# A change to a kernel

A Trainium2 kernel in Tile for eight cores. Each change is traced through the code before it is run; then its result is given, and at the end why.

## The inputs

From the reference program:

~~~python
kernel_name = 'mk_adaln_d1_jaxref_r4_e1c3d7'
~~~

The reference program's inputs, by name, type and shape, before any split over the cores:

~~~text
L0_attn_X: bfloat16 [4, 1024, 512]
L0_attn_Wq: bfloat16 [512, 512]
L0_attn_bq: bfloat16 [512]
L0_attn_Wk: bfloat16 [512, 512]
L0_attn_bk: bfloat16 [512]
L0_attn_Wv: bfloat16 [512, 512]
L0_attn_bv: bfloat16 [512]
L0_attn_Wo: bfloat16 [512, 512]
L0_attn_bo: bfloat16 [512]
L0_ffn_gate_w: bfloat16 [512, 64]
L0_ffn_bias: bfloat16 [64]
L0_ffn_w_gate: bfloat16 [64, 512, 192]
L0_ffn_w_up: bfloat16 [64, 512, 192]
L0_ffn_w_down: bfloat16 [64, 192, 512]
L0_ffn_ws_gate: bfloat16 [512, 192]
L0_ffn_ws_up: bfloat16 [512, 192]
L0_ffn_ws_down: bfloat16 [192, 512]
L0_c: bfloat16 [4, 512]
L0_wmod: bfloat16 [512, 3072]
~~~

## The kernel

This version passes the check below. Parts that the changes do not touch are left out, as marked.

~~~python
import numpy as np
import ml_dtypes
from concourse import mybir, bass
F32 = mybir.dt.float32
BF = mybir.dt.bfloat16
F16 = mybir.dt.float16
I32 = mybir.dt.int32
U32 = mybir.dt.uint32
ACT = mybir.ActivationFunctionType
OP = mybir.AluOpType
AX = mybir.AxisListType
GRP = [list(range(8))]
ALL8 = ("core_a", "core_b", "hbm")
def input_shard_spec():
    return {
        "L0_attn_X": (("core_a", "core_b"), None, None),
        "L0_attn_Wq": ("hbm", None),
        "L0_attn_Wk": ("hbm", None),
        "L0_attn_Wv": ("hbm", None),
        "L0_attn_bq": ("hbm",),
        "L0_attn_bk": ("hbm",),
        "L0_attn_bv": ("hbm",),
# ... lines 23 to 26 left out
    }
def exchange(tc, out, in_, rearrange=None, repeat=None):
    with tc.collective(replica_groups=GRP, shared_outs=[out], sems=1) as cc:
        (recv,) = cc.sems
        n = cc.remote_dma_broadcast_einops(out, in_, remote_sem=recv, rearrange=rearrange, repeat=repeat)
        cc.wait_inc(recv, n, acquire=[out])
def kernel(tc, ins, outs):
# ... lines 34 to 39 left out
    def const(pool, name, arr, dt, eng=None):
        npdt = {F32: np.float32, BF: bfnp, F16: np.float16}[dt]
        t = nc.inline_tensor(np.ascontiguousarray(arr.astype(npdt)), name="c_" + name)
        s = pool.tile(list(arr.shape), dt, name=name)
        (eng or nc.sync).dma_start(s[:], t[:])
        return s
    import contextlib
    with contextlib.ExitStack() as st:
        keep = st.enter_context(tc.sbuf_pool(name="keep", bufs=1))
        ps = st.enter_context(tc.psum_pool(name="ps", bufs=2))
        dram = st.enter_context(tc.tile_pool(name="dram", bufs=1, space=bass.MemoryType.DRAM))
        def psm():
            return ps.tile([128, 512], F32, name="sm", bufs=3)
        modb = keep.tile([128, 4, 2048], F32, name="modb")
        x_all = keep.tile([128, 8, 512], BF, name="x_all")
        WoT = keep.tile([128, 4, 512], BF, name="WoT")
        o_all = [keep.tile([128, 8, 128], F16, name=f"o_all{h}") for h in range(2)]
# ... lines 57 to 61 left out
        mh = keep.tile([128, 8], F32, name="mh")
        nc.vector.memset(mh[:], -0.5)
        wz = p0.tile([128, 512], BF, name="wz")
        nc.vector.memset(wz[:], 0.0)
        dmy2 = p0.tile([128, 8], F32, name="dmy2")
        nc.scalar.activation(dmy2[:], mh[:], ACT.Exp)
        c_sb = p0.tile([4, 512], BF, name="c_sb")
        nc.sync.dma_start(c_sb[:], g["c"][:, :])
        qi = np.arange(128)
        NEG = -1e30
        cst = np.concatenate([np.eye(128), np.where(qi[None, :] > qi[:, None], NEG, 0.0), np.where(qi[:, None] > qi[None, :], NEG, 0.0)], axis=1)
        cb3 = const(keep, "cb3", cst, BF)
        ib, mS, mT = cb3[:, 0:128], cb3[:, 128:256], cb3[:, 256:384]
        x_sb = p0.tile([128, 8, 512], BF, name="x_sb")
        xr = g["X"][0].rearrange("(t p) d -> p t d", p=128)
        nc.sync.dma_start(x_sb[:, 0:2], xr[:, 0:2])
        wm = p0.tile([128, 4, 384], BF, name="wm")
# ... lines 79 to 82 left out
        for nm in ("Wk", "Wq", "Wv"):
            w_sb[nm] = p0.tile([128, 2, 512], BF, name=nm + "s")
            nc.sync.dma_start(w_sb[nm][:], g[nm][:, :].rearrange("(o p) d -> p o d", p=128))
        bqk = p0.tile([128, 2, 2], BF, name="bqk")
        with nc.allow_non_contiguous_dma(reason="bias columns"):
            nc.sync.dma_start(bqk[:, 0, :], g["bq"][:].rearrange("(o p) -> p o", p=128))
            nc.sync.dma_start(bqk[:, 1, :], g["bk"][:].rearrange("(o p) -> p o", p=128))
        if_ = keep.tile([128, 128], F32, name="if_")
        ih = keep.tile([128, 128], F16, name="ih")
        nc.gpsimd.tensor_copy(if_[:], ib)
        nc.gpsimd.tensor_copy(ih[:], ib)
        dmy = p0.tile([128, 8], F32, name="dmy")
        nc.gpsimd.memset(dmy[:], 1.0)
        nc.gpsimd.tensor_tensor(dmy[:], dmy[:], mh[:], OP.pow)
        warm = psm()
        for i in range(14):
            nc.tensor.matmul(warm[:], wz[:, 0:128], wz[:], start=True, stop=True)
        hp = contextlib.ExitStack()
        hp.enter_context(tc.high_priority())
        pt = ps.tile([128, 4, 4], BF, name="sm", bufs=3)
        for i in range(4):
            nc.tensor.transpose(pt[:, i, :], c_sb[:, i * 128:i * 128 + 128], ib[0:4, 0:4])
        cT = p0.tile([128, 16], F32, name="cT")
        nc.vector.tensor_copy(cT[:], pt[:].rearrange("p k b -> p (k b)"))
        e0 = p0.tile([128, 16], F32, name="e0")
        nc.scalar.activation(e0[:], cT[:], ACT.Exp, scale=-1.0)
        nc.vector.tensor_scalar(e0[:], e0[:], 1.0, None, op0=OP.add)
        nc.vector.reciprocal(e0[:], e0[:])
        nc.vector.tensor_tensor(e0[:], e0[:], cT[:], OP.mult)
        sT = p0.tile([128, 2, 16], BF, name="sT")
        nc.vector.tensor_copy(sT[:, 0], e0[:])
        nc.vector.tensor_tensor(sT[:, 1], e0[:], sT[:, 0], OP.subtract)
        pm = psm()
        for j in range(3):
            for i in range(8):
                nc.tensor.matmul(pm[:, j * 4:j * 4 + 4], wm[:, i % 4, j * 128:j * 128 + 128], sT[:, i // 4, (i % 4) * 4:(i % 4) * 4 + 4],
                                 start=i == 0, stop=i == 7, skip_group_check=True)
        mod_mine = p0.tile([128, 12], F32, name="mod_mine")
        nc.vector.tensor_copy(mod_mine[:], pm[:, 0:12])
        modT = p0.tile([128, 8, 12], F32, name="modT")
        exchange(tc, modT[:], mod_mine[:], repeat="R p f -> S p R f")
        mv = modT[:].rearrange("p r f -> p (r f)").rearrange("p (c b) -> p c b", b=4)
        sc1 = p0.tile([128, 8, 5], F32, name="sc1")
        nc.vector.memset(sc1[:], 0.0)
        nc.vector.tensor_copy(sc1[:, :, 0:4], mv[:, 0:8, :])
        scb = p0.tile([128, 8, 1], F32, name="scb")
        nc.vector.tensor_copy(scb[:], sc1[:, :, bass.ds(my_b, 1)])
        nc.vector.tensor_scalar(scb[:, 4:8, :], scb[:, 4:8, :], 1.0, None, op0=OP.add)
        sah = p0.tile([128, 4, 2], BF, name="sah")
        nc.vector.tensor_copy(sah[:, :, 0:1], scb[:, 0:4, :])
        nc.vector.tensor_tensor(sah[:, :, 1:2], scb[:, 0:4, :], sah[:, :, 0:1], OP.subtract)
        hp.close()
        wT = {}
        for nm in ("Wk", "Wq", "Wv"):
            wt = p0.tile([128, 4, 256], BF, name=nm + "T")
            pt = ps.tile([128, 4, 256], BF, name="sm", bufs=3)
            for k in range(4):
                for o in range(2):
                    nc.tensor.transpose(pt[:, k, o * 128:o * 128 + 128], w_sb[nm][:, o, k * 128:k * 128 + 128], ib)
            nc.scalar.copy(wt[:], pt[:])
            wT[nm] = wt
        st6 = p0.tile([128, 8, 6], F32, name="st6")
        mvr = p0.tile([128, 8, 2], F32, name="mvr")
        rstd = p0.tile([128, 8], F32, name="rstd")
        nmr = p0.tile([128, 8], F32, name="nmr")
        hhi = [p0.tile([128, 4, 512], F16, name=f"hhi{n}") for n in range(2)]
        hlo = [p0.tile([128, 4, 512], F16, name=f"hlo{n}") for n in range(2)]
        xn = [p0.tile([128, 512], F32, name="xn", bufs=8) for t in range(8)]
        for n in range(2):
# ... lines 152 to 155 left out
            nc.vector.tensor_scalar(rstd[:, ts], mvr[:, ts, 1], 1e-5, None, op0=OP.add)
            nc.gpsimd.tensor_tensor(rstd[:, ts], rstd[:, ts], mh[:, ts], OP.pow)
            nc.vector.scalar_tensor_tensor(nmr[:, ts], mvr[:, ts, 0], -1.0, rstd[:, ts], OP.mult, OP.mult)
            for t in range(4 * n, 4 * n + 4):
                if t % 2:
                    nc.vector.tensor_scalar(xn[t][:], x_sb[:, t, :], rstd[:, t:t + 1], nmr[:, t:t + 1], op0=OP.mult, op1=OP.add)
                else:
                    nc.scalar.activation(xn[t][:], x_sb[:, t, :], ACT.Identity, scale=rstd[:, t:t + 1], bias=nmr[:, t:t + 1])
            for k in range(4):
                pt = psm()
                for t in range(4):
                    nc.tensor.transpose(pt[:, t * 128:t * 128 + 128], xn[4 * n + t][:, k * 128:k * 128 + 128], if_[:])
                nc.scalar.activation(hhi[n][:, k, :], pt[:], ACT.Identity, scale=scb[:, 4 + k, :])
                nc.vector.scalar_tensor_tensor(hlo[n][:, k, :], pt[:], scb[:, 4 + k, :], hhi[n][:, k, :], OP.mult, OP.subtract)
        sc = float(32.0 ** -0.25)
        pb = psm()
        for qk, nm in ((0, "Wq"), (1, "Wk")):
            for o in range(2):
                for k in range(4):
                    nc.tensor.matmul(pb[:, (qk * 2 + o) * 2:(qk * 2 + o) * 2 + 2], wT[nm][:, k, o * 128:o * 128 + 128], sah[:, k, :], start=k == 0, stop=k == 3, skip_group_check=True)
        bqs = p0.tile([128, 2, 2], F32, name="bqs")
        nc.vector.tensor_reduce(bqs[:].rearrange("p a b -> p (a b)"), pb[:, 0:8].rearrange("p (a b) -> p a b", b=2), axis=AX.X, op=OP.add)
        nc.vector.tensor_tensor(bqs[:], bqs[:], bqk[:], OP.add)
        nc.vector.tensor_scalar(bqs[:], bqs[:], sc, None, op0=OP.mult)
        sar = p0.tile([128, 4, 2, 128], BF, name="sar")
        for k in range(4):
            nc.gpsimd.tensor_copy(sar[:, k], sah[:, k, :].unsqueeze(2).to_broadcast([128, 2, 128]))
        o_mine = [p1.tile([128, 8, 128], F16, name=f"o_mine{h}") for h in range(2)]
        QS = [p1.tile([97, 4, 1024], F16, name=f"QS{o}") for o in range(2)]
        KS = [p1.tile([97, 4, 1024], F16, name=f"KS{o}") for o in range(2)]
        qn = [p1.tile([128, 1024], F16, name=f"qn{o}") for o in range(2)]
        kn = [p1.tile([128, 1024], F16, name=f"kn{o}") for o in range(2)]
        V = p1.tile([128, 8, 8, 33], F16, name="V")
        ql = [p0.tile([128, 1024], F16, name=f"ql{i}") for i in range(4)]
        one_d = nc.inline_tensor(np.ones((1, 4096), np.float16), name="c_one")
        def proj(o, qk, n):
            nm, nat = (("Wq", qn), ("Wk", kn))[qk]
            pq = psm()
            for i in range(8):
                src = hhi[n] if i < 4 else hlo[n]
                nc.tensor.matmul(pq[:], wT[nm][:, i % 4, o * 128:o * 128 + 128], src[:, i % 4, :], start=i == 0, stop=i == 7)
            sl_ = slice(n * 512, n * 512 + 512)
            nc.scalar.activation(nat[o][:, sl_], pq[:], ACT.Identity, scale=sc, bias=bqs[:, qk, o:o + 1])
            q32 = w2.tile([128, 512], F32, name="q32")
            nc.scalar.activation(q32[:], pq[:], ACT.Identity, scale=sc, bias=bqs[:, qk, o:o + 1])
            nc.gpsimd.tensor_tensor(ql[o * 2 + qk][:, sl_], q32[:], nat[o][:, sl_], OP.subtract)
        def stack(o, qk):
            S, nat = ((QS, qn), (KS, kn))[qk]
            lo = ql[o * 2 + qk]
            dh = dram.tile([128, 1024], F16, name=f"dh{o}{qk}")
            dl = dram.tile([128, 1024], F16, name=f"dl{o}{qk}")
            nc.sync.dma_start(dh[:], nat[o][:])
            nc.sync.dma_start(dl[:], lo[:])
            for j, src in enumerate((dh, dl, dh) if qk == 0 else (dh, dh, dl)):
                nc.sync.dma_start(S[o][j * 32:j * 32 + 32, :, :], src[:].rearrange("(h p) f -> p h f", h=4))
        proj(0, 1, 0)
        proj(0, 0, 0)
        nc.gpsimd.memset(V[:, :, :, 32:33], 1.0)
        patx = contextlib.ExitStack()
        pa_ = patx.enter_context(tc.sbuf_pool(name="pat", bufs=2))
        CHB = [[(0, 512, 512)], [(1, 512, 512)], [(2, 512, 512)], [(3, 512, 512)], [(4, 512, 512)], [(5, 640, 384), (7, 896, 128)]]
        CHA = [[(0, 0, 512)], [(1, 128, 384), (3, 384, 128)], [(2, 256, 256), (6, 768, 256)]]
        def row_max(p, order):
            o, pr = p // 2, p % 2
            for qh in order:
                mx = pa_.tile([128, 2, 4, 2], F32, name=f"mxt{qh}")
                for i in range(4 * qh, 4 * qh + 4):
                    W = 128 * (i + 1)
                    for c0 in range(0, W, 512):
                        w = min(512, W - c0)
                        pp = ps.tile([128, 2, 512], F32, name="big", bufs=2)
                        for h in range(2):
                            r0 = 64 * pr + 32 * h
                            nc.tensor.matmul(pp[:, h, 0:w], qn[o][r0:r0 + 32, i * 128:i * 128 + 128], kn[o][r0:r0 + 32, c0:c0 + w], start=True, stop=True, skip_group_check=True)
                        if c0 + w == W:
                            for h in range(2):
                                nc.tensor.matmul(pp[:, h, w - 128:w], ib, mS, start=False, stop=True, skip_group_check=True)
                        nc.vector.tensor_reduce(mx[:, :, i % 4, c0 // 512], pp[:, :, 0:w], axis=AX.X, op=OP.max)
                        yield
                mneg = pa_.tile([128, 8], F32, name="mneg")
                if qh == 0:
                    nc.vector.tensor_scalar(mneg[:], mx[:].rearrange("p h i c -> p (h i) c")[:, :, 0], -1.0, None, op0=OP.mult)
                else:
                    nc.vector.tensor_reduce(mneg[:], mx[:].rearrange("p h i c -> p (h i) c"), axis=AX.X, op=OP.max, negate=True)
                pp = ps.tile([8, 128], F32, name="tr", bufs=1)
                nc.tensor.transpose(pp[0:8, 0:128], mneg[:], if_[:])
                mr = pa_.tile([8, 128], F16, name="mr")
                nc.scalar.copy(mr[:], pp[0:8, 0:128])
                for h in range(2):
                    nc.sync.dma_start(QS[o][96:97, 2 * pr + h, qh * 512:qh * 512 + 512], mr[4 * h:4 * h + 4, :])
                yield
        def soft(p):
            o, pr = p // 2, p % 2
            PTs = [pa_.tile([128, 9, 512], F16, name="PT", bufs=3) for _ in range(2)]
            loc = {}
            def chunk(hh, gi, grp):
                hd = 2 * pr + hh
                pp = psm()
                c0 = 0
                for j, q0, w in grp:
                    nc.tensor.matmul(pp[:, c0:c0 + w], KS[o][:, hd, j * 128:j * 128 + 128], QS[o][:, hd, q0:q0 + w],
                                     start=c0 == 0, stop=True, skip_group_check=True)
                    if q0 == j * 128:
                        nc.tensor.matmul(pp[:, c0:c0 + 128], ib, mT, start=False, stop=True, skip_group_check=True)
                    for q in range(q0, q0 + w, 128):
                        loc[(j, q // 128)] = (gi, c0 + q - q0)
                    c0 += w
                nc.scalar.activation(PTs[hh][:, gi, :], pp[:], ACT.Exp)
            for hh in range(2):
                for gi, grp in enumerate(CHB):
                    chunk(hh, gi, grp)
                    yield
            for hh in range(2):
                for gi, grp in enumerate(CHA):
                    chunk(hh, 6 + gi, grp)
                    yield
            for hh in range(2):
                po = psm()
                for i in range(8):
                    for j in range(i + 1):
                        gi, c0 = loc[(j, i)]
                        nc.tensor.matmul(po[:, i * 33:i * 33 + 33], PTs[hh][:, gi, c0:c0 + 128], V[:, j, p * 2 + hh, :], start=j == 0, stop=j == i, skip_group_check=True)
                    if i % 2:
                        yield
                ou = pa_.tile([128, 8, 33], F32, name="ou")
                nc.scalar.copy(ou[:].rearrange("p i d -> p (i d)"), po[:, 0:264])
                rc = pa_.tile([128, 8, 1], F32, name="rc")
                nc.vector.reciprocal(rc[:], ou[:, :, 32:33])
                c0 = pr * 64 + hh * 32
                nc.gpsimd.tensor_tensor(o_mine[o][:, :, c0:c0 + 32], ou[:, :, 0:32], rc[:].to_broadcast([128, 8, 32]), OP.mult)
        def weave(main, fill, r):
            acc = 0.0
            for _ in main:
                acc += r
                while acc >= 1.0:
                    acc -= 1.0
                    next(fill, None)
            for _ in fill:
                pass
        def vproj():
            pbv = psm()
            for i in range(8):
                nc.tensor.matmul(pbv[:, 0:256], sar[:, i % 4, i // 4, :], wT["Wv"][:, i % 4, :], start=i == 0, stop=i == 7)
            bv2 = p0.tile([128, 256], F32, name="bv2")
            nc.vector.tensor_tensor(bv2[:], pbv[:, 0:256], bv_b[:], OP.add)
            yield
            for t in range(8):
                pv = psm()
                for k in range(4):
                    nc.tensor.matmul(pv[:, 0:256], hhi[t // 4][:, k, (t % 4) * 128:(t % 4) * 128 + 128], wT["Wv"][:, k, :], start=k == 0, stop=k == 3)
                v32 = w2.tile([128, 256], F32, name="v32")
                nc.scalar.copy(v32[:], pv[:, 0:256])
                nc.gpsimd.tensor_tensor(V[:, t, :, 0:32], v32[:].rearrange("p (h d) -> p h d", h=8),
                                        bv2[:].rearrange("p (h d) -> p h d", h=8), OP.add)
                yield
        def fill0():
            proj(0, 1, 1)
            proj(0, 0, 1)
            yield
            stack(0, 1)
            stack(0, 0)
            yield from vproj()
            for n in range(2):
                proj(1, 1, n)
                yield
                proj(1, 0, n)
                yield
            stack(1, 1)
            stack(1, 0)
        for o in range(2):
            nc.sync.dma_start(KS[o][96:97, :, :], one_d[:])
        bv_b = p0.tile([128, 256], BF, name="bv_b")
        nc.sync.dma_start(bv_b[:], g["bv"][:].unsqueeze(0).to_broadcast([128, 256]))
        weave(row_max(0, (0, 1)), fill0(), 1.0)
        exchange(tc, x_all[:], x_sb[:], rearrange="R p S f -> S p R f")
        mf = p0.tile([128, 4, 4, 4], F32, name="mf")
        t0 = p0.tile([128, 4, 4], F32, name="t0")
        for j, sec in ((0, 2), (3, 5)):
            src = mv[:, sec * 4:sec * 4 + 4, :].rearrange("p k b -> p b k")
            nc.vector.tensor_scalar(t0[:], src, 0.0, 2.0, op0=OP.is_ge, op1=OP.mult)
            nc.vector.tensor_scalar(t0[:], t0[:], -1.0, None, op0=OP.add)
            nc.vector.tensor_tensor(mf[:, j], src, t0[:], OP.mult)
            nc.vector.scalar_tensor_tensor(mf[:, j], mf[:, j], 0.25, t0[:], OP.max, OP.mult)
        nc.vector.tensor_copy(mf[:, 1], mv[:, 12:16, :].rearrange("p k b -> p b k"))
        nc.vector.tensor_scalar(mf[:, 2], mv[:, 16:20, :].rearrange("p k b -> p b k"), 1.0, None, op0=OP.add)
        pf = psm()
        nc.tensor.transpose(pf[0:64, 0:128], mf[:].rearrange("p s b k -> p (s b k)"), if_[:])
        mfT = p0.tile([64, 128], F32, name="mfT")
        nc.scalar.copy(mfT[:], pf[0:64, 0:128])
        moddram = dram.tile([4, 4, 512], F32, name="moddram")
        nc.sync.dma_start(moddram[:].rearrange("s b f -> (s b f)").rearrange("(r f) -> r f", f=128), mfT[:])
        s0.close()
        pw = st.enter_context(tc.sbuf_pool(name="pw", bufs=1, side="right"))
        wg = pw.tile([128, 8, 4, 192], BF, name="wg")
        wu = pw.tile([128, 8, 4, 192], BF, name="wu")
        wd = pw.tile([96, 8, 2, 512], BF, name="wd")
        sg = pw.tile([128, 4, 192], BF, name="sg")
        su = pw.tile([128, 4, 192], BF, name="su")
        sd = pw.tile([96, 2, 512], BF, name="sd")
        def load_a():
            for s in range(4):
                nc.sync.dma_start(modb[:, :, s * 512:s * 512 + 512], moddram[s:s + 1, :, :].to_broadcast([128, 4, 512]))
        def load_b():
            for h in range(2):
                nc.sync.dma_start(wg[:, 4 * h:4 * h + 4], g["w_gate"][4 * h:4 * h + 4, :, :].rearrange("e (k p) f -> p e k f", p=128))
            nc.sync.dma_start(sg[:], g["ws_gate"][:, :].rearrange("(k p) f -> p k f", p=128))
            nc.sync.dma_start(su[:], g["ws_up"][:, :].rearrange("(k p) f -> p k f", p=128))
        def load_c():
            for h in range(2):
                nc.sync.dma_start(wu[:, 4 * h:4 * h + 4], g["w_up"][4 * h:4 * h + 4, :, :].rearrange("e (k p) f -> p e k f", p=128))
            nc.sync.dma_start(sd[:], g["ws_down"][:, :].rearrange("(k p) f -> p k f", p=96))
        def load_d():
            for h in range(2):
                nc.sync.dma_start(wd[:, 4 * h:4 * h + 4], g["w_down"][4 * h:4 * h + 4, :, :].rearrange("e (k p) f -> p e k f", p=96))
        tri = const(pw, "tri", np.where(qi[:, None] < qi[None, :], 1.0, 0.0), BF)
        ones = const(pw, "ones", np.ones((128, 128)), BF)
        a12 = const(pw, "a12", np.tile(np.arange(12) * 8.0, (128, 1)), F16)
        b8 = const(pw, "b8", np.tile(np.arange(8) * 1.0, (128, 1)), F16)
        ecol = const(pw, "ecol", np.tile(np.arange(8) + 1.0, (128, 1)), F32)
# ... lines 375 to 381 left out
        dbase = const(pw, "dbase", np.tile(7000.0 - 768.0 * np.arange(8), (128, 1)), F32)
        gw = keep.tile([128, 4, 64], BF, name="gw")
        bo_b = keep.tile([128, 512], BF, name="bo_b")
        eb_b = keep.tile([128, 64], BF, name="eb_b")
        wo_sb = patx.enter_context(tc.sbuf_pool(name="pat2", bufs=1)).tile([128, 4, 512], BF, name="wo_sb")
        def seq(*gs):
            for f in gs:
                r = f()
                if r is not None:
                    yield from r
        def prep_wo():
            nc.sync.dma_start(wo_sb[:], g["Wo"][:, :].rearrange("(o p) d -> p o d", p=128))
            nc.sync.dma_start(gw[:], g["gate_w"][:, :].rearrange("(k p) n -> p k n", p=128))
            nc.sync.dma_start(bo_b[:], g["bo"][:].unsqueeze(0).to_broadcast([128, 512]))
            nc.sync.dma_start(eb_b[:], g["bias"][:].unsqueeze(0).to_broadcast([128, 64]))
        def prep_wot():
            for kk in range(2):
                pt = ps.tile([128, 2, 512], BF, name="sm", bufs=3)
                for k in range(2):
                    for o in range(4):
                        nc.tensor.transpose(pt[:, k, o * 128:o * 128 + 128], wo_sb[:, o, (kk * 2 + k) * 128:(kk * 2 + k) * 128 + 128], ib)
                nc.scalar.copy(WoT[:, kk * 2:kk * 2 + 2, :], pt[:])
                yield
        weave(row_max(1, (1, 0)), seq(lambda: soft(0), prep_wo, load_a), 2.0)
        weave(row_max(2, (1, 0)), seq(lambda: soft(1), load_b), 2.0)
        exchange(tc, o_all[0][:], o_mine[0][:], rearrange="R p S f -> S p R f")
        weave(row_max(3, (1, 0)), seq(lambda: soft(2), load_c, prep_wot), 2.0)
        load_d()
        for _ in soft(3):
            pass
        exchange(tc, o_all[1][:], o_mine[1][:], rearrange="R p S f -> S p R f")
        patx.close()
        s1.close()
        with tc.sbuf_pool(name="ph2", bufs=1, reuse_waits="tile") as p2, tc.sbuf_pool(name="v2", bufs=2, reuse_waits="tile") as v2, contextlib.ExitStack() as st4:
            x1 = p2.tile([128, 4, 512], F32, name="x1")
            h2 = p2.tile([128, 4, 512], F16, name="h2")
            h2T = p2.tile([128, 4, 4, 128], F16, name="h2T")
            lg = p2.tile([128, 4, 64], F32, name="lg")
            st6b = p2.tile([128, 4, 6], F32, name="st6b")
            mv2 = p2.tile([128, 4, 2], F32, name="mv2")
            mh2 = p2.tile([128, 4], F32, name="mh2")
            nc.gpsimd.memset(mh2[:], -0.5)
            rs2 = p2.tile([128, 4], F32, name="rs2")
            for b in range(4):
                pt = ps.tile([128, 4, 128], F16, name="sm", bufs=3)
                for k in range(4):
                    nc.tensor.transpose(pt[:, k, :], o_all[k % 2][:, 2 * b + k // 2, :], ih[:])
                oT = v2.tile([128, 4, 128], F16, name="oT")
                nc.scalar.copy(oT[:], pt[:])
                pa = psm()
                for k in range(4):
                    nc.tensor.matmul(pa[:], oT[:, k, :], WoT[:, k, :], start=k == 0, stop=k == 3)
                t1 = v2.tile([128, 512], F32, name="t1")
                nc.vector.tensor_tensor(t1[:], pa[:], bo_b[:], OP.add)
                nc.vector.tensor_tensor(t1[:], t1[:], modb[:, b, 0:512], OP.mult)
                nc.vector.tensor_tensor(x1[:, b, :], t1[:], x_all[:, 2 * b, :], OP.add)
                nc.vector.bn_stats(st6b[:, b, :], x1[:, b, :])
                nc.vector.bn_aggr(mv2[:, b, :], st6b[:, b, :])
                nc.vector.tensor_scalar(rs2[:, b:b + 1], mv2[:, b, 1:2], 1e-5, None, op0=OP.add)
                nc.gpsimd.tensor_tensor(rs2[:, b:b + 1], rs2[:, b:b + 1], mh2[:, b:b + 1], OP.pow)
                hf = v2.tile([128, 512], F32, name="hf")
                nc.vector.tensor_scalar(hf[:], x1[:, b, :], mv2[:, b, 0:1], rs2[:, b:b + 1], op0=OP.subtract, op1=OP.mult)
                nc.vector.tensor_tensor(hf[:], hf[:], modb[:, b, 1024:1536], OP.mult)
                nc.vector.tensor_tensor(hf[:], hf[:], modb[:, b, 512:1024], OP.add)
                nc.scalar.copy(h2[:, b, :], hf[:])
                h2l = v2.tile([128, 512], F16, name="h2l")
                nc.gpsimd.tensor_tensor(h2l[:], hf[:], h2[:, b, :], OP.subtract)
                pt = ps.tile([128, 8, 128], F16, name="big", bufs=2)
                for k in range(4):
                    nc.tensor.transpose(pt[:, k, :], h2[:, b, k * 128:k * 128 + 128], ih[:])
                    nc.tensor.transpose(pt[:, 4 + k, :], h2l[:, k * 128:k * 128 + 128], ih[:])
                hlT = v2.tile([128, 4, 128], F16, name="hlT")
                nc.vector.tensor_copy(h2T[:, :, b, :], pt[:, 0:4, :])
                nc.scalar.copy(hlT[:], pt[:, 4:8, :])
                pl = psm()
                for i in range(8):
                    nc.tensor.matmul(pl[:, 0:64], (h2T[:, i, b, :] if i < 4 else hlT[:, i - 4, :]), gw[:, i % 4, :], start=i == 0, stop=i == 7)
                nc.vector.tensor_copy(lg[:, b, :], pl[:, 0:64])
            h2d = dram.tile([8, 128, 4, 512], F16, name="h2d")
            h2m = dram.tile([128, 4, 512], F16, name="h2m")
            nc.sync.dma_start(h2m[:], h2[:])
            exchange(tc, h2d[:].rearrange("r p b f -> (r p b f)"), h2m[:].rearrange("p b f -> (p b f)"), repeat="R c -> S (R c)")
            sgm = p2.tile([128, 4, 64], F32, name="sgm")
            nc.scalar.activation(sgm[:], lg[:], ACT.Exp, scale=-1.0)
            nc.vector.tensor_scalar(sgm[:], sgm[:], 1.0, None, op0=OP.add)
            nc.vector.reciprocal(sgm[:], sgm[:])
            sb_ = p2.tile([128, 4, 64], F32, name="sb_")
            nc.vector.tensor_tensor(sb_[:], sgm[:], eb_b[:].unsqueeze(1).to_broadcast([128, 4, 64]), OP.add)
            gsv = sb_[:].rearrange("p b (g e) -> p (b g) e", e=8)
            hi = gsv
            hi4 = p2.tile([128, 32, 4], F32, name="hi4")
            lo4 = p2.tile([128, 32, 4], F32, name="lo4")
# ... lines 474 to 476 left out
            while n > 1:
                n //= 2
                H2 = p2.tile([128, 32, n], F32, name=f"H{n}")
                L2 = p2.tile([128, 32, n], F32, name=f"L{n}")
                M2 = p2.tile([128, 32, n], F32, name=f"M{n}")
# ... lines 482 to 485 left out
                H, L = H2, L2
            gsc = p2.tile([128, 4, 8], F32, name="gsc")
            nc.vector.tensor_tensor(gsc[:], H[:].rearrange("p (b g) o -> p b (g o)", b=4), L[:].rearrange("p (b g) o -> p b (g o)", b=4), OP.add)
            g8 = p2.tile([128, 4, 8], F32, name="g8")
            pen = p2.tile([128, 4, 8], F32, name="pen")
# ... lines 491 to 494 left out
            tmp = p2.tile([128, 4, 64], F32, name="tmp")
            nc.vector.tensor_tensor(tmp[:].rearrange("p b (g e) -> p (b g) e", e=8), gsv,
                                    pen[:].rearrange("p b g -> p (b g)").unsqueeze(2).to_broadcast([128, 32, 8]), OP.add)
            t8 = p2.tile([128, 4, 8], F32, name="t8")
            for b in range(4):
                nc.vector.max(t8[:, b, :], tmp[:, b, :])
            sel = p2.tile([128, 4, 64], F32, name="sel")
            nc.vector.tensor_tensor(sel[:], tmp[:], t8[:, :, 5:6].to_broadcast([128, 4, 64]), OP.is_ge)
            nc.vector.tensor_tensor(sgm[:], sgm[:], sel[:], OP.mult)
            sm = p2.tile([128, 4], F32, name="smm")
# ... lines 505 to 508 left out
            wsend = p2.tile([128, 8, 4, 8], F32, name="wsend")
# ... lines 510 to 512 left out
            wrv = p2.tile([128, 8, 4, 8], F32, name="wrv")
            exchange(tc, wrv[:].rearrange("p c b e -> p c (b e)"), wsend[:].rearrange("p g b e -> p g (b e)"), rearrange="R p S f -> S p R f")
            codeR = p2.tile([128, 8, 4, 8], F32, name="codeR")
            idx = p2.tile([96, 8], U32, name="idx")
            wsl = p2.tile([96, 8], F32, name="wsl")
            with tc.sbuf_pool(name="ph3", bufs=1) as p3:
                msk = p3.tile([128, 8, 4, 8], BF, name="msk")
                wre = p3.tile([128, 8, 4, 8], F16, name="wre")
# ... lines 521 to 528 left out
                tot = p3.tile([128, 256], F32, name="tot")
                nc.vector.tensor_copy(tot[:], pp2[:, 0:256])
                cum = p3.tile([128, 256], F32, name="cum")
                nc.vector.tensor_tensor_scan(cum[:], rsts[:], tot[:], 0.0, OP.mult, OP.add)
                pos = p3.tile([128, 256], F32, name="pos")
                nc.vector.tensor_tensor(pos[:], cum[:], tot[:], OP.subtract)
                nc.vector.tensor_tensor(pos[:], pos[:], pp1[:, 0:256], OP.add)
                val = p3.tile([128, 256], F32, name="val")
                nc.vector.tensor_scalar(val[:], pos[:], 96.0, None, op0=OP.is_lt)
                nc.vector.tensor_tensor(val[:], val[:], mskf, OP.mult)
                posi = p3.tile([128, 256], I32, name="posi")
                nc.vector.tensor_copy(posi[:], pos[:])
                bmi = p3.tile([128, 256], I32, name="bmi")
                nc.vector.tensor_scalar(bmi[:], posi[:], 7, None, op0=OP.bitwise_and)
                bm = p3.tile([128, 256], F32, name="bm")
                nc.vector.tensor_copy(bm[:], bmi[:])
                a8 = p3.tile([128, 256], F32, name="a8")
                nc.vector.tensor_tensor(a8[:], pos[:], bm[:], OP.subtract)
                code = p3.tile([128, 8, 4, 8], F32, name="code")
                cd = p3.tile([128, 256], F32, name="cd")
# ... lines 549 to 556 left out
                av = p3.tile([128, 256], F32, name="av")
                nc.vector.scalar_tensor_tensor(av[:], a8[:], 1.0, val[:], OP.add, OP.mult)
                ah = p3.tile([128, 32, 8], F16, name="ah")
                nc.vector.tensor_scalar(ah[:].rearrange("p t e -> p e t"), av[:].rearrange("p (e t) -> p e t", e=8), -1.0, None, op0=OP.add)
                bh = p3.tile([128, 32, 8], F16, name="bh")
                nc.vector.tensor_copy(bh[:].rearrange("p t e -> p e t"), bm[:].rearrange("p (e t) -> p e t", e=8))
                oA = p3.tile([128, 32, 96], F16, name="oA")
                oB = p3.tile([128, 32, 64], F16, name="oB")
# ... lines 565 to 568 left out
                fld = p3.tile([128, 3, 4, 8, 8], F16, name="fld")
# ... lines 570 to 573 left out
                oBF = p3.tile([128, 3, 32, 64], F16, name="oBF")
# ... lines 575 to 580 left out
                pr = p3.tile([96, 3, 8, 8], F32, name="pr")
                nc.vector.tensor_tensor(pr[:].rearrange("p f e b -> p f e b"), px[0:96, 0:192].rearrange("p (f e b) -> p f e b", f=3, e=8),
                                        dmk[:].unsqueeze(1).unsqueeze(3).to_broadcast([96, 3, 8, 8]), OP.mult)
                slot = p3.tile([96, 3, 8], F32, name="slot")
                for f in range(3):
                    nc.vector.tensor_reduce(slot[:, f, :], pr[:, f].rearrange("p e b -> p b e"), axis=AX.X, op=OP.add)
                idf = p3.tile([96, 8], F32, name="idf")
                nc.vector.scalar_tensor_tensor(idf[:], slot[:, 1, :], 512.0, slot[:, 0, :], OP.mult, OP.add)
                nc.vector.tensor_copy(idx[:], idf[:])
                wsd = dram.tile([8, 8, 12], F32, name="wsd")
                with nc.allow_non_contiguous_dma(reason="slot weights"):
                    for e in range(8):
                        nc.scalar.dma_start(wsd[e].rearrange("b a -> a b"), slot[e * 12:e * 12 + 12, 2, :])
                    nc.scalar.dma_start(wsl[:], wsd[:].rearrange("e b a -> (b a) e"))
            p4 = st4.enter_context(tc.sbuf_pool(name="ph4", bufs=1, reuse_waits="tile"))
            v4 = st4.enter_context(tc.sbuf_pool(name="v4", bufs=2, reuse_waits="tile"))
            h2rows = h2d[:].rearrange("r p b f -> (r p b) f")
            XT = p4.tile([128, 4, 8, 96], F16, name="XT")
            for b in range(8):
                xb = v4.tile([96, 512], F16, name="xb", bufs=4)
                nc.gpsimd.indirect_dma_start(out=xb[:], out_offset=None, in_=h2rows, in_offset=bass.IndirectOffsetOnAxis(ap=idx[:, b:b + 1], axis=0), compute_op=OP.bypass)
                pt = ps.tile([128, 4, 128], F16, name="sm", bufs=3)
# ... lines 603 to 605 left out
            Y = p4.tile([96, 8, 512], BF, name="Y")
            for e in range(8):
                pg = ps.tile([96, 4, 128], F32, name="sm", bufs=3)
# ... lines 609 to 612 left out
                sl = v4.tile([96, 2, 96], F32, name="sl")
                nc.scalar.activation(sl[:], pg[:, 0:2, 0:96], ACT.Silu)
                ae = v4.tile([96, 2, 96], BF, name="ae")
# ... lines 616 to 620 left out
            Ym = dram.tile([96, 8, 512], BF, name="Ym")
            Yd = dram.tile([8, 96, 8, 512], BF, name="Yd")
            nc.sync.dma_start(Ym[:], Y[:])
            exchange(tc, Yd[:].rearrange("r p b f -> (r p b f)"), Ym[:].rearrange("p b f -> (p b f)"), repeat="R c -> S (R c)")
            sa_ = p4.tile([96, 2, 512], BF, name="sa_")
            for f in range(2):
                pgs = ps.tile([128, 1024], F32, name="big", bufs=2)
# ... lines 628 to 631 left out
                ss = v4.tile([96, 512], F32, name="ss")
                nc.scalar.activation(ss[:], pgs[0:96, 0:512], ACT.Silu)
                nc.vector.tensor_tensor(sa_[:, f, :], ss[:], pgs[0:96, 512:1024], OP.mult)
            kk_ = p4.tile([128, 4, 64], F32, name="kk_")
            pos_c = p4.tile([128, 8, 32], F32, name="pos_c")
            crv = codeR[:].rearrange("p d b e -> p d (b e)")
            nc.vector.tensor_scalar(pos_c[:], crv, 0.5, None, op0=OP.is_gt)
            key = p4.tile([128, 8, 32], F32, name="key")
# ... lines 640 to 642 left out
            k8 = p4.tile([128, 4, 8], F32, name="k8")
# ... lines 644 to 646 left out
            kidx = p4.tile([128, 4, 8], U32, name="kidx")
            nc.vector.tensor_copy(kidx[:], k8[:])
            Yrows = Yd[:].rearrange("r p b f -> (r p b) f")
            omine = p4.tile([128, 4, 512], BF, name="omine")
            for b in range(4):
                G = [v4.tile([128, 512], BF, name=f"G{k}", bufs=2) for k in range(6)]
# ... lines 653 to 661 left out
                t1 = v4.tile([128, 512], F32, name="t2")
                nc.vector.tensor_tensor(t1[:], po[:], modb[:, b, 1536:2048], OP.mult)
                nc.vector.tensor_tensor(omine[:, b, :], t1[:], x1[:, b, :], OP.add)
                oall = v4.tile([128, 8, 512], BF, name="oall")
# ... lines 666 to 669 left out
~~~

## The check

Each version is built for the chip and then run in the instruction-level simulator with its race detector on. The run must end, and the outputs must be finite and agree with the reference within bounds. A version can fail by a data race, a semaphore race, a deadlock, NaN or inf, wrong values, a read of memory that it has not written, or a refusal by the build. The simulator fills memory that was never written with NaN and refuses most reads of bytes that still belong to an earlier tile. Tile gives a tile its slot at its first write; tiles of one tag take their slots in the order in which the code first writes them, while other ready work may be reordered; a deadlock over slots is found when the kernel is built. The race detector takes semaphore waits and drains, with what follows from them, as order. Queue order serves between TensorE's matmuls and transposes, except in the row-tile case below; on another engine it does not order a compute instruction's write after an earlier compute instruction's read, whatever the distance. It also counts as data races, when nothing orders them, two engines on one PSUM bank and 32-partition quadrant, reads included; two matmuls from different row tiles of one tiling mode into one bank and quadrant; and two Pool instructions in which different Q7 cores both read or both write the same 16 partitions, the cores being counted from each operand's start partition. A wait on an engine's compute instruction covers its earlier compute instructions. Most reads of SBUF or PSUM bytes last written under another tensor's name are refused, padding included.

## Change 1, to the kernel above

~~~diff
--- before.py
+++ after.py
@@ -162,11 +162,13 @@
                 else:
                     nc.scalar.activation(xn[t][:], x_sb[:, t, :], ACT.Identity, scale=rstd[:, t:t + 1], bias=nmr[:, t:t + 1])
             for k in range(4):
-                pt = psm()
+                if k % 2 == 0:
+                    ptw = ps.tile([128, 2, 512], F32, name="big", bufs=2)
+                pt = ptw[:, k % 2, :]
                 for t in range(4):
                     nc.tensor.transpose(pt[:, t * 128:t * 128 + 128], xn[4 * n + t][:, k * 128:k * 128 + 128], if_[:])
-                nc.scalar.activation(hhi[n][:, k, :], pt[:], ACT.Identity, scale=scb[:, 4 + k, :])
-                nc.vector.scalar_tensor_tensor(hlo[n][:, k, :], pt[:], scb[:, 4 + k, :], hhi[n][:, k, :], OP.mult, OP.subtract)
+                nc.scalar.activation(hhi[n][:, k, :], pt, ACT.Identity, scale=scb[:, 4 + k, :])
+                nc.vector.scalar_tensor_tensor(hlo[n][:, k, :], pt, scb[:, 4 + k, :], hhi[n][:, k, :], OP.mult, OP.subtract)
         sc = float(32.0 ** -0.25)
         pb = psm()
         for qk, nm in ((0, "Wq"), (1, "Wk")):
@@ -231,7 +233,7 @@
                             for h in range(2):
                                 nc.tensor.matmul(pp[:, h, w - 128:w], ib, mS, start=False, stop=True, skip_group_check=True)
                         nc.vector.tensor_reduce(mx[:, :, i % 4, c0 // 512], pp[:, :, 0:w], axis=AX.X, op=OP.max)
-                        yield
+                        yield 0.07 + 2 * w / 960, mx[0:1, 0, i % 4, c0 // 512:c0 // 512 + 1]
                 mneg = pa_.tile([128, 8], F32, name="mneg")
                 if qh == 0:
                     nc.vector.tensor_scalar(mneg[:], mx[:].rearrange("p h i c -> p (h i) c")[:, :, 0], -1.0, None, op0=OP.mult)
@@ -242,33 +244,36 @@
                 mr = pa_.tile([8, 128], F16, name="mr")
                 nc.scalar.copy(mr[:], pp[0:8, 0:128])
                 for h in range(2):
-                    nc.sync.dma_start(QS[o][96:97, 2 * pr + h, qh * 512:qh * 512 + 512], mr[4 * h:4 * h + 4, :])
-                yield
+                    nc.scalar.dma_start(QS[o][96:97, 2 * pr + h, qh * 512:qh * 512 + 512], mr[4 * h:4 * h + 4, :])
         def soft(p):
             o, pr = p // 2, p % 2
-            PTs = [pa_.tile([128, 9, 512], F16, name="PT", bufs=3) for _ in range(2)]
+            PTs = [ppt.tile([128, 9, 512], F16, name="PT") for _ in range(2)]
             loc = {}
             def chunk(hh, gi, grp):
                 hd = 2 * pr + hh
                 pp = psm()
                 c0 = 0
+                diag = []
                 for j, q0, w in grp:
                     nc.tensor.matmul(pp[:, c0:c0 + w], KS[o][:, hd, j * 128:j * 128 + 128], QS[o][:, hd, q0:q0 + w],
                                      start=c0 == 0, stop=True, skip_group_check=True)
                     if q0 == j * 128:
-                        nc.tensor.matmul(pp[:, c0:c0 + 128], ib, mT, start=False, stop=True, skip_group_check=True)
+                        diag.append(c0)
                     for q in range(q0, q0 + w, 128):
                         loc[(j, q // 128)] = (gi, c0 + q - q0)
                     c0 += w
                 nc.scalar.activation(PTs[hh][:, gi, :], pp[:], ACT.Exp)
+                for c0 in diag:
+                    blk = PTs[hh][:, gi, c0:c0 + 128]
+                    nc.gpsimd.affine_select(blk, blk, [[1, 128]], OP.is_ge, 0.0, base=0, channel_multiplier=-1)
             for hh in range(2):
                 for gi, grp in enumerate(CHB):
                     chunk(hh, gi, grp)
-                    yield
+                    yield 0.3
             for hh in range(2):
                 for gi, grp in enumerate(CHA):
                     chunk(hh, 6 + gi, grp)
-                    yield
+                    yield 0.3
             for hh in range(2):
                 po = psm()
                 for i in range(8):
@@ -276,29 +281,36 @@
                         gi, c0 = loc[(j, i)]
                         nc.tensor.matmul(po[:, i * 33:i * 33 + 33], PTs[hh][:, gi, c0:c0 + 128], V[:, j, p * 2 + hh, :], start=j == 0, stop=j == i, skip_group_check=True)
                     if i % 2:
-                        yield
+                        yield (0.1, 0.2, 0.35, 0.45)[i // 2]
                 ou = pa_.tile([128, 8, 33], F32, name="ou")
                 nc.scalar.copy(ou[:].rearrange("p i d -> p (i d)"), po[:, 0:264])
                 rc = pa_.tile([128, 8, 1], F32, name="rc")
                 nc.vector.reciprocal(rc[:], ou[:, :, 32:33])
                 c0 = pr * 64 + hh * 32
                 nc.gpsimd.tensor_tensor(o_mine[o][:, :, c0:c0 + 32], ou[:, :, 0:32], rc[:].to_broadcast([128, 8, 32]), OP.mult)
-        def weave(main, fill, r):
-            acc = 0.0
-            for _ in main:
-                acc += r
-                while acc >= 1.0:
-                    acc -= 1.0
-                    next(fill, None)
-            for _ in fill:
-                pass
+        loads = []
+        def gated(src):
+            if loads:
+                dst, el, dr = loads.pop(0)
+                nc.gpsimd.tensor_copy(el, src)
+                nc.sync.dma_start(dst, dr)
+        def weave(main, fill, alpha):
+            budget = 0.0
+            for d, src in main:
+                gated(src)
+                budget += d * alpha
+                while budget > 0.0:
+                    c = next(fill, None)
+                    if c is None:
+                        return
+                    budget -= c
         def vproj():
             pbv = psm()
             for i in range(8):
                 nc.tensor.matmul(pbv[:, 0:256], sar[:, i % 4, i // 4, :], wT["Wv"][:, i % 4, :], start=i == 0, stop=i == 7)
             bv2 = p0.tile([128, 256], F32, name="bv2")
             nc.vector.tensor_tensor(bv2[:], pbv[:, 0:256], bv_b[:], OP.add)
-            yield
+            yield 1.0
             for t in range(8):
                 pv = psm()
                 for k in range(4):
@@ -307,26 +319,28 @@
                 nc.scalar.copy(v32[:], pv[:, 0:256])
                 nc.gpsimd.tensor_tensor(V[:, t, :, 0:32], v32[:].rearrange("p (h d) -> p h d", h=8),
                                         bv2[:].rearrange("p (h d) -> p h d", h=8), OP.add)
-                yield
+                yield 0.53
         def fill0():
             proj(0, 1, 1)
+            yield 0.1
             proj(0, 0, 1)
-            yield
+            yield 3.6
             stack(0, 1)
             stack(0, 0)
             yield from vproj()
             for n in range(2):
-                proj(1, 1, n)
-                yield
-                proj(1, 0, n)
-                yield
+                for qk in (1, 0):
+                    proj(1, qk, n)
+                    yield 2.1
             stack(1, 1)
             stack(1, 0)
+        def maxes():
+            for p in range(4):
+                yield from row_max(p, (0, 1) if p == 0 else (1, 0))
         for o in range(2):
             nc.sync.dma_start(KS[o][96:97, :, :], one_d[:])
         bv_b = p0.tile([128, 256], BF, name="bv_b")
         nc.sync.dma_start(bv_b[:], g["bv"][:].unsqueeze(0).to_broadcast([128, 256]))
-        weave(row_max(0, (0, 1)), fill0(), 1.0)
         exchange(tc, x_all[:], x_sb[:], rearrange="R p S f -> S p R f")
         mf = p0.tile([128, 4, 4, 4], F32, name="mf")
         t0 = p0.tile([128, 4, 4], F32, name="t0")
@@ -344,6 +358,11 @@
         nc.scalar.copy(mfT[:], pf[0:64, 0:128])
         moddram = dram.tile([4, 4, 512], F32, name="moddram")
         nc.sync.dma_start(moddram[:].rearrange("s b f -> (s b f)").rearrange("(r f) -> r f", f=128), mfT[:])
+        for sec in range(4):
+            for b in range(4):
+                loads.append((modb[:, b, sec * 512:sec * 512 + 512], modb[0:1, b, sec * 512:sec * 512 + 1], moddram[sec:sec + 1, b, :].to_broadcast([128, 512])))
+        main = maxes()
+        weave(main, fill0(), 0.8)
         s0.close()
         pw = st.enter_context(tc.sbuf_pool(name="pw", bufs=1, side="right"))
         wg = pw.tile([128, 8, 4, 192], BF, name="wg")
@@ -352,21 +371,15 @@
         sg = pw.tile([128, 4, 192], BF, name="sg")
         su = pw.tile([128, 4, 192], BF, name="su")
         sd = pw.tile([96, 2, 512], BF, name="sd")
-        def load_a():
-            for s in range(4):
-                nc.sync.dma_start(modb[:, :, s * 512:s * 512 + 512], moddram[s:s + 1, :, :].to_broadcast([128, 4, 512]))
-        def load_b():
-            for h in range(2):
-                nc.sync.dma_start(wg[:, 4 * h:4 * h + 4], g["w_gate"][4 * h:4 * h + 4, :, :].rearrange("e (k p) f -> p e k f", p=128))
-            nc.sync.dma_start(sg[:], g["ws_gate"][:, :].rearrange("(k p) f -> p k f", p=128))
-            nc.sync.dma_start(su[:], g["ws_up"][:, :].rearrange("(k p) f -> p k f", p=128))
-        def load_c():
-            for h in range(2):
-                nc.sync.dma_start(wu[:, 4 * h:4 * h + 4], g["w_up"][4 * h:4 * h + 4, :, :].rearrange("e (k p) f -> p e k f", p=128))
-            nc.sync.dma_start(sd[:], g["ws_down"][:, :].rearrange("(k p) f -> p k f", p=96))
-        def load_d():
-            for h in range(2):
-                nc.sync.dma_start(wd[:, 4 * h:4 * h + 4], g["w_down"][4 * h:4 * h + 4, :, :].rearrange("e (k p) f -> p e k f", p=96))
+        ppt = patx.enter_context(tc.sbuf_pool(name="ppt", bufs=4))
+        for t, nm in ((wg, "w_gate"), (wu, "w_up")):
+            for e in range(8):
+                loads.append((t[:, e], t[0:1, e, 0, 0:1], g[nm][e, :, :].rearrange("(k p) f -> p k f", p=128)))
+        loads.append((sg[:], sg[0:1, 0, 0:1], g["ws_gate"][:, :].rearrange("(k p) f -> p k f", p=128)))
+        loads.append((su[:], su[0:1, 0, 0:1], g["ws_up"][:, :].rearrange("(k p) f -> p k f", p=128)))
+        loads.append((sd[:], sd[0:1, 0, 0:1], g["ws_down"][:, :].rearrange("(k p) f -> p k f", p=96)))
+        for e in range(8):
+            loads.append((wd[:, e], wd[0:1, e, 0, 0:1], g["w_down"][e, :, :].rearrange("(k p) f -> p k f", p=96)))
         tri = const(pw, "tri", np.where(qi[:, None] < qi[None, :], 1.0, 0.0), BF)
         ones = const(pw, "ones", np.ones((128, 128)), BF)
         a12 = const(pw, "a12", np.tile(np.arange(12) * 8.0, (128, 1)), F16)
@@ -384,16 +397,10 @@
         bo_b = keep.tile([128, 512], BF, name="bo_b")
         eb_b = keep.tile([128, 64], BF, name="eb_b")
         wo_sb = patx.enter_context(tc.sbuf_pool(name="pat2", bufs=1)).tile([128, 4, 512], BF, name="wo_sb")
-        def seq(*gs):
-            for f in gs:
-                r = f()
-                if r is not None:
-                    yield from r
-        def prep_wo():
-            nc.sync.dma_start(wo_sb[:], g["Wo"][:, :].rearrange("(o p) d -> p o d", p=128))
-            nc.sync.dma_start(gw[:], g["gate_w"][:, :].rearrange("(k p) n -> p k n", p=128))
-            nc.sync.dma_start(bo_b[:], g["bo"][:].unsqueeze(0).to_broadcast([128, 512]))
-            nc.sync.dma_start(eb_b[:], g["bias"][:].unsqueeze(0).to_broadcast([128, 64]))
+        nc.sync.dma_start(wo_sb[:], g["Wo"][:, :].rearrange("(o p) d -> p o d", p=128))
+        nc.sync.dma_start(gw[:], g["gate_w"][:, :].rearrange("(k p) n -> p k n", p=128))
+        nc.sync.dma_start(bo_b[:], g["bo"][:].unsqueeze(0).to_broadcast([128, 512]))
+        nc.sync.dma_start(eb_b[:], g["bias"][:].unsqueeze(0).to_broadcast([128, 64]))
         def prep_wot():
             for kk in range(2):
                 pt = ps.tile([128, 2, 512], BF, name="sm", bufs=3)
@@ -401,13 +408,20 @@
                     for o in range(4):
                         nc.tensor.transpose(pt[:, k, o * 128:o * 128 + 128], wo_sb[:, o, (kk * 2 + k) * 128:(kk * 2 + k) * 128 + 128], ib)
                 nc.scalar.copy(WoT[:, kk * 2:kk * 2 + 2, :], pt[:])
-                yield
-        weave(row_max(1, (1, 0)), seq(lambda: soft(0), prep_wo, load_a), 2.0)
-        weave(row_max(2, (1, 0)), seq(lambda: soft(1), load_b), 2.0)
-        exchange(tc, o_all[0][:], o_mine[0][:], rearrange="R p S f -> S p R f")
-        weave(row_max(3, (1, 0)), seq(lambda: soft(2), load_c, prep_wot), 2.0)
-        load_d()
-        for _ in soft(3):
+                yield 0.6
+        def fill1():
+            yield from soft(0)
+            yield from soft(1)
+            exchange(tc, o_all[0][:], o_mine[0][:], rearrange="R p S f -> S p R f")
+            yield from prep_wot()
+            yield from soft(2)
+            yield from soft(3)
+        fill = fill1()
+        weave(main, fill, 0.8)
+        while loads:
+            dst, el, dr = loads.pop(0)
+            nc.sync.dma_start(dst, dr)
+        for _ in fill:
             pass
         exchange(tc, o_all[1][:], o_mine[1][:], rearrange="R p S f -> S p R f")
         patx.close()
~~~

### Trace

1. The diff, hunk by hunk:
- Normalisation transposes: `pt` moves from tag "sm" to halves of `ptw` [128,2,512] F32, tag "big" (two banks).
- `row_max` yields a cost and a one-element slice of `mx`; the QS row-96 DMA moves to the ACT queue; the tail yield goes.
- `soft`: `PTs` moves to pool `ppt`; the `mT` matmul is replaced by `affine_select` on Pool.
- `weave` becomes budget-driven; `loads`/`gated` add Pool copies and sync DMAs.
- `fill0` and `vproj` get costs; `maxes()` chains the four `row_max`.
- The first weave moves below the x_all exchange and the `moddram` store.
- `load_a` to `load_d` become list entries; `ppt` has bufs=4.
- `prep_wo` is issued directly; `fill1` orders soft, exchange and `prep_wot`.

2. Transposes. For k=0 the tile is created and half 0 used; k=1 uses half 1; k=2 makes the next tile. Each half is 512×4 = 2048 B, one whole bank. ACT then DVE read the bank that PE wrote. PSUM is 3 "sm" + 2×2 "big" + 1 "tr" = 8 banks, unchanged. Does PE writing half 1 meet ACT reading half 0? These are different banks, and the Trainium skill's PSUM page states that accesses to different banks run clean. Later `row_max` tiles of "big" wait for the slot's release.

3. Does `row_max` run ahead of its projections? Costs are 1.137, 0.870, 0.603 and 0.337 for w=512, 384, 256 and 128. Half qh=0 sums 2.947, qh=1 sums 7.493, one p is 10.44, or 8.352 after ×0.8.
- First trip: budget 0.337×0.8 = 0.27. `proj(0,1,1)` costs 0.1, 0.17 remains, so `proj(0,0,1)` is written too. Both precede qh=1 of p=0, which reads columns 512 to 1023.
- Middle: fill0 cumulative costs are 0.1, 3.7, 4.7, 8.94 after V, then 11.04, 13.14, 15.24, 17.34. The last projection starts once the budget exceeds 15.24; after p=0 and p=1 the budget is 16.70. All `proj(1,...)` therefore precede p=2, which reads `qn[1]` and `kn[1]`.
- Last: after p=2's first yield the budget is 17.61 > 17.34, so both `stack(1,...)` run and `None` returns.
The `return` leaves `main` suspended, not closed, because the outer name still holds it.

4. Is anything of p0 used after `s0.close()`? The suspended `row_max` reads `qn`, `kn`, `ib`, `mS`, `if_`, in p1 or keep. `soft` reads KS, QS and V. `mv`, `mf`, `ql`, `sar` and `bv_b` have their last uses above the close. This holds.

5. Gated loads. The 16 modb entries go in the first 16 of 25 yields; `modb` is complete in program order before ph2. 27 entries follow against 48−25 = 23 remaining yields, so four wd loads go in `while loads`. The copy's source `mx[0:1, 0, i % 4, c0 // 512:...]` was written by the reduce just above that yield. Destinations such as `t[0:1, e, 0, 0:1]` are [1,1] in SBUF, legal for Pool, starting at partition 0. The DMA then overwrites the element; Tile tracks that write-after-write. Shapes: wg[:, e] is [128,4,192] against 512×192 split by k; wd[:, e] is [96,2,512] against 192×512. The moddram source is [1,512] broadcast to 128. `moddram` is stored above the weave.

6. Does `soft` run ahead of its QS row 96? soft(0) and soft(1) are written in the second weave. The tail of p=1 is written when `main` advances to p=2, in the first weave. Each soft costs 18×0.3+2.2 = 7.6; the remaining budget is (9.303+10.44)×0.8 = 15.795. Fill reaches 15.2, then `prep_wot`'s first part at 15.8, and stops. soft(2) and soft(3) come in the closing loop, after p=3's tail, which runs when the `for` asks for the next item. The exchange of `o_mine[0]` follows soft(1).

7. ACT-issued DMA. `mr` is written by `nc.scalar.copy` and read by the DMA; queue order alone would not guarantee it, but Tile sets the semaphore from the tracked access. No wait goes round: the copy does not depend on the DMA in the same trip, and reuse of `mr` depends only on earlier DMAs.

8. Mask. `affine_select` with pattern [[1,128]] and multiplier −1 keeps q−p ≥ 0. `mT` masked p > q, the same set. Diagonals: group (5,640,384),(7,896,128) gives c0 = 0 and 384; (2,256,256),(6,768,256) gives 0 and 256. Fill is 0, what Exp of −1e30 gave. The PE read follows Pool by Tile's dependency; source and destination are SBUF from partition 0, so each core keeps its partitions. Without the mT matmul, the first matmul's start clears the bank and later pieces overwrite disjoint columns.

9. Can Exp overflow before the select? Row maxima cover only causal scores, so a masked score may exceed the maximum; fp16 overflows above a difference of about 11.1. A selected-out inf becomes 0 and reaches no matmul. Score scale depends on drawn inputs that the code does not print, so this remains a risk, not a derived failure.

10. Slots and space. `ppt` takes 4×9216 = 36864 B where `pat` held 27648, growth 9216. After s0 closes, keep is about 52 KB, p1 49 KB, pat 3 KB, pw 47 KB plus left-out constants, ppt 37 KB, pat2 4 KB: near 193 KB against about 208 KiB. First writes of PT follow PTs[0], PTs[1]; soft(2) reuses soft(0)'s slots after its reads. `po` is held across yields, but only `soft` takes "sm" there, so no cycle forms.

11. No certain fault was found. The riskiest new access is the Exp without its mask, closed for the values by `affine_select(..., 0.0, ...)`; an inf noticed on the way is the chief rival. The next is `row_max(2)` reading `qn[1]`, closed by 16.70 > 15.24. The forecast is a pass.

Verdict before the run: it passes the check (chance of passing: 66 in 100).

### Result

The version produced NaN or inf.

~~~text
concourse.bass_interp.WorkerFailure: Worker process crashed during simulation: 1 (exit code 1), 2 (exit code 1), 3 (exit code 1), 4 (exit code 1), 5 (exit code 1), 6 (exit code 1), 7 (exit code 1), 8 (exit code 1)
Worker 1 raised bass_rust.NonfiniteError: dt.float32@sm_964_set:[[512, 128], [1, 512]]_acted has 14 nonfinite elements, 0.0213623046875%
(The other workers' errors are in this exception's `raised`, and on stderr.)
~~~

## Trying a fix

Step 9 names this fault. `sm_964` is likely a score tile of `chunk`: 14 of 65536 elements match the printed percentage and suggest isolated masked scores above the causal maximum. A bound before Exp is needed; `min` 10.0 on diagonal blocks supplies it and keeps the mask on Pool.

~~~diff
--- before.py
+++ after.py
@@ -263,4 +263,6 @@
                         loc[(j, q // 128)] = (gi, c0 + q - q0)
                     c0 += w
+                for c0 in diag:
+                    nc.vector.tensor_scalar(pp[:, c0:c0 + 128], pp[:, c0:c0 + 128], 10.0, None, op0=OP.min)
                 nc.scalar.activation(PTs[hh][:, gi, :], pp[:], ACT.Exp)
                 for c0 in diag:
~~~

Causal scores less their maximum stay near zero, so 10.0 leaves them alone; exp(10) is about 22026, inside fp16, and `affine_select` then writes 0 over the masked ones. The clamp is a 4-byte PSUM write after all matmuls of the tile, ordered by Tile before Exp. It adds no space. The risk is a fault past the first Exp, such as the in-place select or a late gated load, that this stop hid. Chance of passing: 80 in 100.

The patched version passed the check.

The run confirms that bounding the diagonal blocks before Exp removes the nonfinite result; the patched version was not run on a chip. The clamp cures the fault and keeps the mask on Pool, at the price of one VectorE instruction per diagonal block between the matmuls and Exp. The forecast's "Causal scores less their maximum stay near zero" is false: they are at most near zero and may lie far below, where `min` leaves them alone too.

## Why change 1 failed

The deciding rule, that a nonfinite result of an activation stops the run even if a later instruction replaces it, comes from the message and from the check.

Row 96 of QS bounds only the causal scores, because `row_max` adds `mS` before its reduce. In the kernel before the change, `nc.tensor.matmul(pp[:, c0:c0 + 128], ib, mT, start=False, ...)` protected the rest: masked scores reached Exp near −1e30. `affine_select` writes its 0.0 only after the activation. Whether the limit met is float32's or the fp16 output's is not stated.

On a chip the select would replace these elements by 0.0 before the value matmul reads them, so only the checker objects; this was not run.

The trace in hindsight. Step 9 found the place and dismissed it: "A selected-out inf becomes 0 and reaches no matmul", then "this remains a risk, not a derived failure". It tested only where an inf could travel, although NaN or inf in the activation's result is itself a failure. Step 11 then called the Exp "closed for the values" by `affine_select(..., 0.0, ...)`, a line that comes after the activation, and left "an inf noticed on the way", which is what happened, as the chief rival to its forecast of a pass.

The diff removes the only line that brought the masked scores near −1e30 before Exp. Their size depends on inputs that are not printed, so certainty was not available, but the pass rested on no bound at all. The patched version supplies one on the diagonal blocks, the only blocks of the score tiles with masked scores, and it does not depend on how large those scores are.

The recount of steps 3, 5, 6 and 10 agrees: 12 yields per `row_max`, 25 and 23 across the weaves, four loads left over, 15.795 of budget, and 9216 B of growth.

To carry over. When a causal mask moves from before Exp to after it, check that something before Exp bounds the masked scores from above, such as a subtracted maximum that covers them or a clamp; if nothing does, a later select does not stop a nonfinite check on the activation.
